# A change to a kernel

A Trainium2 kernel in Tile for eight cores. Each change is traced through the code before it is run; then its result is given, and at the end why.

## The inputs

From the reference program:

~~~python
kernel_name = 'mk_flamingo_gated_d1_seqx_r8_0db9f5'
~~~

The reference program's inputs, by name, type and shape, before any split over the cores:

~~~text
x: bfloat16 [32, 64, 512]
ctx_4096: bfloat16 [32, 64, 512]
g_xattn: bfloat16 [1]
g_ffn: bfloat16 [1]
L0_xattn_Wq: bfloat16 [512, 4096]
L0_xattn_Wk: bfloat16 [512, 512]
L0_xattn_Wv: bfloat16 [512, 512]
L0_xattn_Wo: bfloat16 [4096, 512]
L0_ffn_router_w: bfloat16 [512, 16]
L0_ffn_router_b: bfloat16 [16]
L0_ffn_router_bias: bfloat16 [16]
L0_ffn_ew1: bfloat16 [16, 512, 128]
L0_ffn_eb1: bfloat16 [16, 128]
L0_ffn_ew2: bfloat16 [16, 512, 128]
L0_ffn_eb2: bfloat16 [16, 128]
L0_ffn_ew3: bfloat16 [16, 128, 512]
L0_ffn_eb3: bfloat16 [16, 512]
L0_ffn_sw1: bfloat16 [512, 256]
L0_ffn_sb1: bfloat16 [256]
L0_ffn_sw2: bfloat16 [512, 256]
L0_ffn_sb2: bfloat16 [256]
L0_ffn_sw3: bfloat16 [256, 512]
L0_ffn_sb3: bfloat16 [512]
~~~

## The kernel

This version passes the check below.

~~~python
import math
from concourse import bass, mybir
from concourse.libnrt import (
    PhysicalAddress,
    get_dma_mask_from_physical,
    logical_to_physical_core_id,
)
from concourse.masks import make_identity
BF = mybir.dt.bfloat16
F32 = mybir.dt.float32
ALU = mybir.AluOpType
ACT = mybir.ActivationFunctionType
AX = mybir.AxisListType
D = 512
KT = 4
NB = 4
NG = 4
NH = 8
E = 16
EPS = 1e-5
SCALE = 1.0 / math.sqrt(128.0)
def input_shard_spec():
    ax = ("core_a", "core_b", "hbm")
    return {"x": (ax, None, None), "ctx_4096": (ax, None, None)}
def kernel(tc, ins, outs):
    nc = tc.nc
    ins = {n: v[tuple(slice(None) for _ in v.shape)] for n, v in ins.items()}
    x, ctx = ins["x"], ins["ctx_4096"]
    out = outs[0][:, :, :]
    xf = x.rearrange("(i b) s d -> i (b s) d", i=2)
    cf = ctx.rearrange("(i b) s d -> i (b s) d", i=2)
    outf = out.rearrange("(r i b) s d -> r i (b s) d", r=8, i=2)
    import contextlib
    with contextlib.ExitStack() as st:
        cp = st.enter_context(tc.sbuf_pool(name="const", bufs=1))
        wp = st.enter_context(tc.sbuf_pool(name="work", bufs=3))
        ps = st.enter_context(tc.psum_pool(name="ps", bufs=1))
        st.enter_context(tc.manual_schedule(engines={mybir.EngineType.SP}))
        nc.scalar.preload_act_table_set("exp_and_others")
        ident = cp.tile([128, 128], BF, name="ident")
        make_identity(nc, ident[:])
        mhalf = cp.tile([128, 2], F32, name="mhalf")
        nc.vector.memset(mhalf[:], -0.5)
        warm = cp.tile([128, D], BF, name="warm", tag="warm")
        nc.vector.memset(warm[:], 0.0)
        wps = ps.tile([128, D], F32, name="wps", tag="S", bufs=2)
        for _ in range(11):
            nc.tensor.matmul(wps[:], warm[:, 0:128], warm[:], start=True, stop=True)
        x_sb = cp.tile([128, 2, D], BF, name="x_sb")
        c_sb = cp.tile([128, 2, D], BF, name="c_sb")
        nc.sync.dma_start(out=x_sb[:, 0, :], in_=xf[0])
        nc.scalar.dma_start(out=x_sb[:, 1, :], in_=xf[1])
        nc.sync.dma_start(out=c_sb[:, 0, :], in_=cf[0])
        nc.scalar.dma_start(out=c_sb[:, 1, :], in_=cf[1])
        wk = cp.tile([128, KT, D], BF, name="wk", tag="wk")
        wv = cp.tile([128, KT, D], BF, name="wv")
        wq_d = ins["L0_xattn_Wq"].rearrange("(p k) n -> p k n", k=KT)
        wo_d = ins["L0_xattn_Wo"].rearrange("(g h p) n -> g p h n", g=NG, p=128)
        wqp = [cp.tile([128, 2, KT, NH * 128], BF, name=f"wq{j}", tag=f"wq{j}") for j in range(2)]
        wq = [wqp[g // 2][:, g % 2] for g in range(NG)]
        wo = [cp.tile([128, NH, D], BF, name=f"wo{g}", tag=f"wo{g}") for g in range(NG)]
        def load_q(g):
            nc.sync.dma_start(out=wq[g], in_=wq_d[:, :, g * 1024:(g + 1) * 1024])
        def load_o(g):
            nc.sync.dma_start(out=wo[g][:], in_=wo_d[g])
        nc.sync.dma_start(out=wk[:], in_=ins["L0_xattn_Wk"].rearrange("(p k) n -> p k n", k=KT))
        for z in range(2):
            nc.sync.dma_start(out=wq[0][:, :, z * 512:(z + 1) * 512], in_=wq_d[:, :, z * 512:(z + 1) * 512])
        nc.sync.dma_start(out=wv[:], in_=ins["L0_xattn_Wv"].rearrange("(p k) n -> p k n", k=KT))
        load_q(1)
        brow = cp.tile([128, 2, 128], BF, name="brow")
        nc.gpsimd.memset(brow[:], 0.0)
        nc.sync.dma_start(out=brow[0:16, 0, :], in_=ins["L0_ffn_eb1"])
        nc.sync.dma_start(out=brow[0:16, 1, :], in_=ins["L0_ffn_eb2"])
        srow = cp.tile([128, 2, 256], BF, name="srow")
        nc.gpsimd.memset(srow[:], 0.0)
        nc.sync.dma_start(out=srow[0:1, 0, :], in_=ins["L0_ffn_sb1"].unsqueeze(0))
        nc.sync.dma_start(out=srow[0:1, 1, :], in_=ins["L0_ffn_sb2"].unsqueeze(0))
        b3 = cp.tile([128, D], BF, name="b3")
        nc.gpsimd.memset(b3[:], 0.0)
        nc.sync.dma_start(out=b3[0:16, :], in_=ins["L0_ffn_eb3"])
        nc.sync.dma_start(out=b3[16:17, :], in_=ins["L0_ffn_sb3"].unsqueeze(0))
        rw = cp.tile([128, KT, E], BF, name="rw")
        nc.sync.dma_start(out=rw[:], in_=ins["L0_ffn_router_w"].rearrange("(p k) n -> p k n", k=KT))
        rbb = cp.tile([128, 2, E], BF, name="rbb")
        nc.gpsimd.memset(rbb[:], 0.0)
        nc.sync.dma_start(out=rbb[0:1, 0, :], in_=ins["L0_ffn_router_b"].unsqueeze(0))
        nc.sync.dma_start(out=rbb[:, 1, :], in_=ins["L0_ffn_router_bias"].partition_broadcast(128))
        gg = cp.tile([128, 2], BF, name="gg")
        nc.sync.dma_start(out=gg[:, 0:1], in_=ins["g_xattn"].partition_broadcast(128))
        nc.sync.dma_start(out=gg[:, 1:2], in_=ins["g_ffn"].partition_broadcast(128))
        for g in range(2, NG):
            load_q(g)
        for g in range(NG):
            load_o(g)
        sw1 = cp.tile([128, KT, 256], BF, name="sw1")
        sw2 = cp.tile([128, KT, 256], BF, name="sw2")
        sw3 = cp.tile([128, 2, D], BF, name="sw3")
        nc.sync.dma_start(out=sw1[:], in_=ins["L0_ffn_sw1"].rearrange("(p k) n -> p k n", k=KT))
        nc.sync.dma_start(out=sw2[:], in_=ins["L0_ffn_sw2"].rearrange("(p k) n -> p k n", k=KT))
        nc.sync.dma_start(out=sw3[:], in_=ins["L0_ffn_sw3"].rearrange("(a p) n -> p a n", p=128))
        ew = cp.tile([128, E, 3 * KT, 128], BF, name="ew")
        for q in range(4):
            es = slice(4 * q, 4 * q + 4)
            nc.sync.dma_start(out=ew[:, es, 0:KT, :], in_=ins["L0_ffn_ew1"][es].rearrange("e (p k) n -> p e k n", k=KT))
            nc.sync.dma_start(out=ew[:, es, KT:2 * KT, :], in_=ins["L0_ffn_ew2"][es].rearrange("e (p k) n -> p e k n", k=KT))
            nc.sync.dma_start(out=ew[:, es, 2 * KT:, :], in_=ins["L0_ffn_ew3"][es].rearrange("e p (k n) -> p e k n", k=KT))
        ewf = ew[:].rearrange("p e k n -> p (e k n)")
        NS, NX = 6, 4
        loop = [None]
        def sl_of(n):
            return bass.ds(loop[0], 1) if n == "i" else slice(n, n + 1)
        def ln_stats(srcs, tag):
            n = len(srcs)
            mv = wp.tile([128, n, 2], F32, name=f"mv{tag}")
            for i, s in enumerate(srcs):
                stt = wp.tile([128, 6], F32, name=f"bst{tag}{i}", tag="bst")
                nc.vector.bn_stats(out=stt[:], in_=s)
                nc.vector.bn_aggr(out=mv[:, i, :], in_=stt[:])
            return mv
        def ln_rstd(mv, n, tag):
            rs = wp.tile([128, n], F32, name=f"rs{tag}")
            nc.gpsimd.tensor_scalar_add(rs[:], mv[:, :, 1], EPS)
            nc.gpsimd.tensor_tensor(out=rs[:], in0=rs[:], in1=mhalf[:, 0:n], op=ALU.pow)
            return rs
        def ln_apply(src, dst, mv, rs, i):
            nc.vector.tensor_scalar(out=dst, in0=src, scalar1=mv[:, i, 0:1], scalar2=rs[:, i:i + 1], op0=ALU.subtract, op1=ALU.mult)
        hsT_all = cp.tile([128, KT, NB, 2, 64], BF, name="hsT_all")
        hsT = [hsT_all[:, :, :, z, :] for z in range(2)]
        def transpose_rows(src):
            pt = ps.tile([128, KT, 128], BF, name="pt", tag="T", bufs=2)
            sv = src.rearrange("p (c k) -> p k c", k=KT)
            for k in range(KT):
                nc.tensor.transpose(pt[:, k, :], sv[:, k, :], ident[:])
            return pt
        mvx = ln_stats([x_sb[:, i, :] for i in range(2)], "a")
        rsx = None
        for i in range(2):
            pt = transpose_rows(c_sb[:, i, :])
            (nc.scalar.copy if i == 0 else nc.vector.tensor_copy)(
                hsT[0][:, :, 2 * i:2 * i + 2], pt[:].rearrange("p k (b s) -> p k b s", b=2))
            if i == 0:
                rsx = ln_rstd(mvx, 2, "a")
        xns = []
        for i in range(2):
            xn = wp.tile([128, D], BF, name=f"xn{i}", tag="xn", bufs=2)
            ln_apply(x_sb[:, i, :], xn[:], mvx, rsx, i)
            xns.append(xn)
        for i in range(2):
            pt = transpose_rows(xns[i][:])
            (nc.vector.tensor_copy if i == 0 else nc.scalar.copy)(
                hsT[1][:, :, 2 * i:2 * i + 2], pt[:].rearrange("p k (b s) -> p k b s", b=2))
        kT = [cp.tile([128, NB, 128], BF, name=f"kT{g}") for g in range(NG)]
        vv = [cp.tile([128, D], BF, name=f"vv{b}") for b in range(NB)]
        qT = [[cp.tile([128, 2, NH, 64], BF, name=f"qT{g}_{t}", tag=f"qT{0 if (g, t) == (3, 0) else g}_{t}") for t in range(2)] for g in range(NG)]
        oT = [[cp.tile([128, NH, 128], BF, name=f"oT{g}_{t}") for t in range(2)] for g in range(NG)]
        def k_proj(g, part):
            pk = ps.tile([128, NB, 64], F32, name="pk", tag="Q", bufs=2)
            for k in range(KT):
                nc.tensor.matmul(pk[:], wk[:, k, g * 128:(g + 1) * 128], hsT[part][:, k], start=k == 0, stop=k == KT - 1)
            dst = kT[g][:, :, part * 64:part * 64 + 64]
            if g % 2 == 0:
                nc.vector.tensor_scalar_mul(dst, pk[:], SCALE)
            else:
                nc.scalar.activation(dst, pk[:], ACT.Copy, scale=SCALE)
        def v_proj(b):
            pk = ps.tile([128, D], F32, name="pk", tag="Q", bufs=2)
            for k in range(KT):
                nc.tensor.matmul(pk[:], hsT_all[:, k, b].rearrange("p z s -> p (z s)"), wv[:, k, :], start=k == 0, stop=k == KT - 1)
            nc.vector.tensor_copy(vv[b][:], pk[:])
        def q_proj(g, hp, on_dve=None, t=None):
            bs = slice(0, NB) if t is None else slice(2 * t, 2 * t + 2)
            nb = bs.stop - bs.start
            pq = ps.tile([128, 2, nb, 64], F32, name="pq", tag="Q", bufs=2)
            for hh in range(2):
                h = 2 * hp + hh
                for k in range(KT):
                    nc.tensor.matmul(pq[:, hh], wq[g][:, k, h * 128:(h + 1) * 128], hsT[1][:, k, bs], start=k == 0, stop=k == KT - 1)
            for z in ((0, 1) if t is None else (t,)):
                dst = qT[g][z][:, :, 2 * hp:2 * hp + 2, :].rearrange("p b h s -> p h b s")
                src = pq[:, :, 2 * z:2 * z + 2, :] if t is None else pq[:]
                (nc.vector.tensor_copy if (on_dve if on_dve is not None else z) else nc.scalar.copy)(dst, src)
        po = [ps.tile([128, D], F32, name=f"po{i}", tag="P", bufs=2) for i in range(2)]
        def o_proj(g, t, half):
            for h in range(4 * half, 4 * half + 4):
                nc.tensor.matmul(po[t][:], oT[g][t][:, h, :], wo[g][:, h, :], start=g == 0 and h == 0, stop=g == 3 and h == 7)
        def s_stage(g, b):
            s_ps = ps.tile([128, 4, 128], F32, name="s_ps", tag="S", bufs=2)
            for j in range(4):
                nc.tensor.matmul(s_ps[:, j, :], qT[g][b // 2][:, b % 2, 2 * j:2 * j + 2, :].rearrange("p h s -> p (h s)"), kT[g][:, b, :], start=True, stop=True)
            nm = wp.tile([128, 4], F32, name="nm", tag="nm")
            nc.vector.tensor_reduce(out=nm[:], in_=s_ps[:], axis=AX.X, op=ALU.max, negate=True)
            p_sb = wp.tile([128, 4, 128], BF, name="p_sb", tag="p_sb")
            sm = wp.tile([128, 4], F32, name="sm", tag="sm")
            for j in range(4):
                nc.scalar.activation(p_sb[:, j, :], s_ps[:, j, :], ACT.Exp, bias=nm[:, j:j + 1], scale=1.0, accum_out=sm[:, j:j + 1])
            return p_sb, sm
        def norm_stage(p_sb, sm):
            ri = wp.tile([128, 4], F32, name="ri", tag="ri")
            nc.vector.reciprocal(ri[:], sm[:])
            pn = wp.tile([128, 4, 128], BF, name="pn", tag="pn", bufs=3)
            nc.gpsimd.tensor_mul(pn[:], p_sb[:], ri[:].unsqueeze(2).to_broadcast([128, 4, 128]))
            return pn
        def t_stage(pn):
            t_ps = ps.tile([128, 4, 128], BF, name="t_ps", tag="T", bufs=2)
            for j in range(4):
                nc.tensor.transpose(t_ps[:, j, :], pn[:, j, :], ident[:])
            pT = wp.tile([128, 4, 128], BF, name="pT", tag="pT", bufs=2)
            nc.vector.tensor_copy(pT[:], t_ps[:])
            return pT
        def av_stage(g, b, pT, on_act=False, tag="T"):
            o_ps = ps.tile([128, NH, 64], F32, name="o_ps", tag=tag, bufs=2)
            nc.tensor.matmul(o_ps[:].rearrange("p h s -> p (h s)"), vv[b][:, g * 128:(g + 1) * 128], pT[:].rearrange("p j c -> p (j c)"), start=True, stop=True)
            (nc.scalar.copy if on_act else nc.vector.tensor_copy)(oT[g][b // 2][:, :, b % 2 * 64:b % 2 * 64 + 64], o_ps[:])
        x1 = cp.tile([128, 2, D], F32, name="x1")
        xT = cp.tile([128, 2, KT, 128], BF, name="xT")
        gT = cp.tile([128, 2, 128], BF, name="gT")
        tg = cp.tile([128, 2], F32, name="tg")
        tie_i = cp.tile([128, E], mybir.dt.int32, name="tie_i")
        rbias = cp.tile([128, E], F32, name="rbias")
        g8 = cp.tile([128, 2, 8], F32, name="g8")
        gate = cp.tile([128, 2, E + 1], BF, name="gate")
        tie_f = cp.tile([128, E], F32, name="tie_f")
        keyc = cp.tile([128, E], F32, name="keyc")
        kp = cp.tile([128, 1], F32, name="kp")
        kp_i = cp.tile([128, 1], mybir.dt.int32, name="kp_i")
        ones = cp.tile([128, 128], BF, name="ones")
        mask = cp.tile([128, 2, E], BF, name="mask")
        key = cp.tile([128, 2, 2, E], F32, name="key")
        k16 = cp.tile([128, 2, E], F32, name="k16")
        offs = cp.tile([128, 2, 32], mybir.dt.int32, name="offs")
        hot = cp.tile([128, 2, E], BF, name="hot")
        def gates():
            nc.gpsimd.iota(tie_i[:], pattern=[[1, E]], base=0, channel_multiplier=0)
            nc.vector.tensor_copy(tie_f[:], tie_i[:])
            nc.vector.tensor_scalar_add(keyc[:], tie_f[:], 1.0)
            nc.gpsimd.iota(kp_i[:], pattern=[[1, 1]], base=1, channel_multiplier=1)
            nc.vector.memset(kp[:], -1.0)
            nc.vector.tensor_copy(kp[0:16, :], kp_i[0:16, :])
            nc.gpsimd.memset(gT[:], 0.0)
            nc.gpsimd.memset(ones[:], 1.0)
            nc.scalar.activation(tg[:], gg[:], ACT.Exp, scale=2.0)
            nc.vector.tensor_scalar_add(tg[:], tg[:], 1.0)
            nc.vector.reciprocal(tg[:], tg[:])
            nc.vector.tensor_scalar(out=tg[:], in0=tg[:], scalar1=-2.0, scalar2=1.0, op0=ALU.mult, op1=ALU.add)
            nc.vector.scalar_tensor_tensor(out=rbias[:], in0=tie_f[:], scalar=-5e-7, in1=rbb[:, 1, :], op0=ALU.mult, op1=ALU.add)
            nc.vector.memset(g8[:], -1e30)
            nc.vector.memset(gate[:], 1.0)
        def chain(t, hold=(0, 0)):
            nc.vector.scalar_tensor_tensor(out=x1[:, t, :], in0=po[t][:], scalar=tg[:, 0:1], in1=x_sb[:, t, :], op0=ALU.mult, op1=ALU.add)
            yield
            mv = ln_stats([x1[:, t, :]], f"b{t}")
            yield
            rs = ln_rstd(mv, 1, f"b{t}")
            yield
            xn = wp.tile([128, D], BF, name=f"xm{t}", tag="xn", bufs=2)
            ln_apply(x1[:, t, :], xn[:], mv, rs, 0)
            yield
            for _ in range(hold[0]):
                yield
            pt = transpose_rows(xn[:])
            nc.vector.tensor_copy(xT[:, t], pt[:])
            yield
            lg_ps = ps.tile([128, E], F32, name="lg_ps", tag="T", bufs=2)
            for k in range(KT):
                nc.tensor.matmul(lg_ps[:], xT[:, t, k, :], rw[:, k, :], start=k == 0, stop=False)
            nc.tensor.matmul(lg_ps[:], ones[:], rbb[:, 0, :], start=False, stop=True)
            yield
            nlm = wp.tile([128, 1], F32, name="nlm", tag="nlm")
            nc.vector.tensor_reduce(out=nlm[:], in_=lg_ps[:], axis=AX.X, op=ALU.max, negate=True)
            pe_ = wp.tile([128, E], F32, name="pe_", tag="pe_")
            pse = wp.tile([128, 1], F32, name="pse", tag="pse")
            nc.scalar.activation(pe_[:], lg_ps[:], ACT.Exp, bias=nlm[:], scale=1.0, accum_out=pse[:])
            yield
            pri = wp.tile([128, 1], F32, name="pri", tag="pri")
            nc.vector.reciprocal(pri[:], pse[:])
            yield
            sc = wp.tile([128, E], F32, name="sc", tag="sc")
            nc.vector.scalar_tensor_tensor(out=sc[:], in0=pe_[:], scalar=pri[:], in1=rbias[:], op0=ALU.mult, op1=ALU.add)
            yield
            nc.vector.tensor_reduce(out=g8[:, t, 0:4], in_=sc[:].rearrange("p (a b) -> p a b", b=4), axis=AX.X, op=ALU.max)
            yield
            gs8 = wp.tile([128, 8], F32, name="gs8", tag="gs8")
            nc.vector.max(out=gs8[:], in_=g8[:, t, :])
            yield
            msk = wp.tile([128, 4], F32, name="msk", tag="msk")
            nc.vector.tensor_scalar(out=msk[:], in0=g8[:, t, 0:4], scalar1=gs8[:, 1:2], scalar2=1.0, op0=ALU.is_ge, op1=ALU.subtract)
            yield
            mg = wp.tile([128, E], F32, name="mg", tag="mg")
            nc.vector.scalar_tensor_tensor(
                out=mg[:].rearrange("p (a b) -> p a b", b=4),
                in0=msk[:].unsqueeze(2).to_broadcast([128, 4, 4]), scalar=1e30,
                in1=sc[:].rearrange("p (a b) -> p a b", b=4), op0=ALU.mult, op1=ALU.add)
            yield
            ms8 = wp.tile([128, 8], F32, name="ms8", tag="ms8")
            nc.vector.max(out=ms8[:], in_=mg[:])
            yield
            nc.vector.tensor_scalar(out=mask[:, t, :], in0=mg[:], scalar1=ms8[:, 1:2], scalar2=None, op0=ALU.is_ge)
            yield
            for _ in range(hold[1]):
                yield
            cnt = ps.tile([128, E], F32, name="cnt", tag="QT"[t], bufs=2)
            nc.tensor.matmul(cnt[:], ones[:], mask[:, t, :], start=True, stop=True)
            yield
            nc.vector.scalar_tensor_tensor(out=key[:, t, 0, :], in0=cnt[:], scalar=0.5, in1=keyc[:], op0=ALU.is_ge, op1=ALU.mult)
            yield
            nc.vector.max(out=k16[:, t, 0:8], in_=key[:, t, 0, :])
            yield
            nc.vector.tensor_scalar(out=offs[:, t, 1:9], in0=k16[:, t, 0:8], scalar1=1.0, scalar2=1536.0, op0=ALU.max, op1=ALU.mult)
            if t == 1:
                nc.vector.tensor_tensor(out=offs[:, 1, 0:1], in0=k16[:, 0, NS:NS + 1], in1=k16[:, 1, NS:NS + 1], op=ALU.max)
            nc.vector.tensor_copy(offs[:, t, 21:22], k16[:, t, NS:NS + 1])
            yield
            nc.vector.scalar_tensor_tensor(out=gate[:, t, 0:E], in0=mg[:], scalar=ms8[:, 1:2], in1=sc[:], op0=ALU.is_ge, op1=ALU.mult)
            yield
            nc.vector.scalar_tensor_tensor(out=key[:, t, 1, :], in0=key[:, t, 0, :], scalar=k16[:, t, 7:8], in1=key[:, t, 0, :], op0=ALU.is_lt, op1=ALU.mult)
            yield
            gate_T(t)
            nc.vector.max(out=k16[:, t, 8:16], in_=key[:, t, 1, :])
            yield
            nc.vector.tensor_scalar(out=hot[:, t, :], in0=k16[:, t, :], scalar1=kp[:], scalar2=None, op0=ALU.is_equal)
            yield
            nc.vector.tensor_copy(offs[:, t, 20:21], k16[:, t, NS + NX:NS + NX + 1])
            nc.vector.tensor_scalar(out=offs[:, t, 9:1 + E], in0=k16[:, t, 8:16], scalar1=1.0, scalar2=1536.0, op0=ALU.max, op1=ALU.mult)
            yield
        def gate_T(t):
            gT_ps = ps.tile([17, 128], BF, name="gT_ps", tag="QT"[t], bufs=2)
            nc.tensor.transpose(gT_ps[:], gate[:, t, :], ident[:])
            nc.vector.tensor_copy(gT[0:17, t, :], gT_ps[:])
        nh = [0]
        def block(t, w1, w2, b1, b2, rows, gate_s, w3):
            nh[0] += 1
            hp = ps.tile([128, 2, 128], F32, name="hp", tag="Q" if nh[0] <= 2 else "QT"[nh[0] // 2 % 2], bufs=2)
            for j, (w, bb) in enumerate(((w1, b1), (w2, b2))):
                for k in range(KT):
                    nc.tensor.matmul(hp[:, j, :], w(k), xT[:, t, k, :], start=k == 0, stop=False)
                nc.tensor.matmul(hp[:, j, :], bb, rows, start=False, stop=True)
            th = wp.tile([128, 128], F32, name="th", tag="th", bufs=4)
            nc.scalar.activation(th[:], hp[:, 0, :], ACT.Tanh, scale=0.5)
            yield
            g2 = hp[:, 1, :]
            if gate_s is not None:
                g2 = wp.tile([128, 128], F32, name="g2", tag="g2", bufs=3)[:]
                nc.vector.tensor_mul(g2, hp[:, 1, :], gate_s)
                yield
            sl = wp.tile([128, 128], F32, name="sl", tag="sl", bufs=3)
            nc.vector.scalar_tensor_tensor(out=sl[:], in0=th[:], scalar=1.0, in1=hp[:, 0, :], op0=ALU.add, op1=ALU.mult)
            yield
            hh = wp.tile([128, 128], BF, name="hh", tag="hs" if gate_s is None else "hh", bufs=2 if gate_s is None else 5)
            if gate_s is None:
                nc.vector.scalar_tensor_tensor(out=hh[:], in0=sl[:], scalar=0.5, in1=g2, op0=ALU.mult, op1=ALU.mult)
            else:
                nc.vector.tensor_mul(hh[:], sl[:], g2)
            yield (hh, w3)
        def shared_block(t, a):
            cs = slice(a * 128, a * 128 + 128)
            return block(t, lambda k: sw1[:, k, cs], lambda k: sw2[:, k, cs], srow[:, 0, cs], srow[:, 1, cs], ones[:], None, sw3[:, a, :])
        o1 = [{}, {}]
        def slot_block(t, n, gate_s):
            o = o1[t][n] - 1536
            return block(
                t,
                lambda k: ewf[:, bass.ds(o + k * 128, 128)],
                lambda k: ewf[:, bass.ds(o + (KT + k) * 128, 128)],
                brow[:, 0, :], brow[:, 1, :], hot[:, t, sl_of(n)].to_broadcast([128, 128]),
                gate_s, ewf[:, bass.ds(o + 2 * KT * 128, 512)])
        y = [None, None]
        def down(t, h, w3, first=False):
            nc.tensor.matmul(y[t][:], h, w3, start=first, stop=False)
        gsb = cp.tile([128, 2, NS, 128], BF, name="gsb", tag="wk")
        def gate_bc(t, ns, dst):
            gp = ps.tile([128, len(ns), 128], F32, name="gp", tag="S", bufs=2)
            for z, n in enumerate(ns):
                nc.tensor.matmul(gp[:, z, :], hot[:, t, sl_of(n)].to_broadcast([128, 128]), gT[:, t, :], start=True, stop=True)
            nc.scalar.activation(dst, gp[:], ACT.Copy, scale=0.5)
        def gates_bc(t):
            for i in range(0, NS, 3):
                gate_bc(t, list(range(i, i + 3)), gsb[:, t, i:i + 3, :])
        why = "offsets are built from expert indices 0..15"
        PE_ = [mybir.EngineType.PE]
        def slot_regs(t, n0, n):
            _, v = nc.values_load_multi_w_load_instructions(
                offs[0:1, t, 1 + n0:1 + n0 + n], engines=PE_, min_val=1536, max_val=16 * 1536, skip_runtime_bounds_check_because=why)
            o1[t].update(zip(range(n0, n0 + n), v))
        def one_slot(t, n, gate_s):
            *_, (h, w3) = slot_block(t, n, gate_s)
            nc.tensor.matmul(y[t][:], h[:], w3, start=False, stop=True)
        def overflow_tile(t):
            gx = wp.tile([128, NX, 128], BF, name="gx", tag="gx", bufs=1)
            ns = list(range(NS, NS + NX))
            slot_regs(t, NS, NX)
            gate_bc(t, ns, gx[:])
            for z, n in enumerate(ns):
                one_slot(t, n, gx[:, z, :])
            more = nc.values_load(offs[0:1, t, 20:21], min_val=0, max_val=16, skip_runtime_bounds_check_because=why)
            with tc.If(more > 0):
                with tc.For_i(NS + NX, E, 1) as i:
                    _, (o,) = nc.values_load_multi_w_load_instructions(
                        offs[0:1, t, bass.ds(i + 1, 1)], engines=PE_, min_val=1536, max_val=16 * 1536,
                        skip_runtime_bounds_check_because=why)
                    o1[t]["i"] = o
                    loop[0] = i
                    gs = wp.tile([128, 1, 128], BF, name="gs", tag="gs", bufs=1)
                    gate_bc(t, ["i"], gs[:])
                    one_slot(t, "i", gs[:, 0, :])
        def overflow():
            _, v = nc.values_load_multi_w_load_instructions(
                offs[0:1, 1, 0:1 + NS], min_val=0, max_val=16 * 1536, skip_runtime_bounds_check_because=why)
            o1[1] = dict(enumerate(nc.s_assert_within(r, min_val=1536, max_val=16 * 1536, skip_runtime_bounds_check_because=why) for r in v[1:]))
            with tc.If(v[0] > 0):
                for t in range(2):
                    live = nc.values_load(offs[0:1, t, 21:22], min_val=0, max_val=16, skip_runtime_bounds_check_because=why)
                    with tc.If(live > 0):
                        overflow_tile(t)
        res = [cp.tile([128, D], BF, name=f"res{t}", tag=("warm", "res1")[t]) for t in range(2)]
        rv = [cp.tile([128, 8, w], BF, name=f"rv{z}", tag=g) for z, (w, g) in enumerate(((D, "wq0"), (D // 2, "wq1"), (D // 2, "wo0")))]
        ccs = []
        def bias3(t, start=False):
            nc.tensor.matmul(y[t][:], gT[:, t, :], b3[:], start=start, stop=False)
        ready, n_down = [[], []], [0, 0]
        def down(t, final=False):
            h, w3 = ready[t].pop(0)
            nc.tensor.matmul(y[t][:], h[:], w3, start=n_down[t] == 0, stop=final)
            n_down[t] += 1
        def blk(t, b):
            g = b()
            next(g)
            if ready[t]:
                down(t)
            for r in g:
                if r is not None:
                    ready[t].append(r)
        def run(t, blocks, between, lag, last=False, drain=True, tail=()):
            cur = None
            def steps(g, n):
                for j, r in enumerate(g):
                    between(n, j)
                    if r is not None:
                        ready[t].append(r)
            for n, b in enumerate(blocks):
                g = b()
                next(g)
                while len(ready[t]) > lag:
                    down(t)
                if cur is not None:
                    steps(*cur)
                cur = (g, n)
            for f in tail:
                f()
            steps(*cur)
            while ready[t] and drain:
                down(t, last and len(ready[t]) == 1)
        def open_y(t):
            y[t] = ps.tile([128, D], F32, name=f"y{t}", tag="P", bufs=2)
        def finish_res(t):
            for hs in halves[t]:
                nc.vector.scalar_tensor_tensor(out=res[t][:, hs], in0=y[t][:, hs], scalar=tg[:, 1:2], in1=x1[:, t, hs], op0=ALU.mult, op1=ALU.add)
            nc.sync.dma_start(out=outf[0, t], in_=res[t][:])
        halves = [[slice(0, D)], [slice(0, D // 2), slice(D // 2, D)]]
        def send(t):
            if t == 0:
                ccs.append(st.enter_context(tc.collective(
                    replica_groups=[list(range(8))], shared_outs=[r[:] for r in rv], sems=3)))
            cc = ccs[0]
            for arm in tc.SwitchCoreId([mybir.EngineType.Pool, mybir.EngineType.SP]):
                rank = arm.logical % 8
                if rank == 0 and t == 0:
                    cc.wait_entry_barrier(synchronizes=[r[:] for r in rv])
                if rank != 0:
                    src = arm.pa.phys
                    dst = logical_to_physical_core_id(arm.logical - rank, arm.node_id_4, trn_type="TRN2")
                    mask = get_dma_mask_from_physical(src, dst)
                    pa = PhysicalAddress.from_phys(dst)
                    es = [e for e in range(16) if mask >> e & 1][:8]
                    m = sum(1 << e for e in es)
                for z, hs in enumerate(halves[t]):
                    sem, dstt = cc.sems[t + z], rv[t + z]
                    if rank == 0:
                        cc.wait_inc(sem, 7 * 8, acquire=[dstt[:]])
                        nc.sync.dma_start(out=outf[1:8, t].rearrange("r p d -> p r d")[:, :, hs], in_=dstt[:, 1:8, :])
                    else:
                        cc.remote_dma(dstt[:, rank, :], res[t][:, hs], remote_sem=sem, pid=pa.pnc, routing_id=pa.rid, dma_engine_mask=m)
        def O(g, t):
            return [lambda h=h: o_proj(g, t, h) for h in range(2)]
        def Q(g, ps_, t=None):
            return [lambda p=p: q_proj(g, p, t=t) for p in ps_]
        def V(*bs):
            return [lambda b=b: v_proj(b) for b in bs]
        units = [(g, 2 * t + b) for t in range(2) for g in range(NG) for b in range(2)]
        npump = [(0, 0)] * 10 + [(0, 2), (1, 2), (2, 3), (3, 3), (3, 4), (2, 0)]
        SH0 = [lambda a=a: blk(0, lambda: shared_block(0, a)) for a in range(2)]
        SL0 = [lambda n=n: blk(0, lambda: slot_block(0, n, gsb[:, 0, n, :])) for n in range(NS)]
        fills = [
            (Q(1, (1, 2)), V(0)), (Q(1, (3,)), Q(2, (0,)) + V(1)),
            (Q(2, (1,)), Q(2, (2,))), (Q(2, (3,)), Q(3, (0, 1), 0)),
            (Q(3, (2, 3), 0), O(0, 0)[:1]), ([], O(0, 0)[1:]),
            ([], O(1, 0)), (V(2), []),
            ([], O(2, 0)), (V(3), []),
            ([], O(3, 0)), (Q(3, (0, 1), 1), []),
            (Q(3, (2, 3), 1), O(0, 1)[:1]), ([], O(0, 1)[1:] + SH0[:1]),
            ([], O(1, 1)[:1] + SH0[1:]), ([], O(1, 1)[1:]),
        ]
        for part in range(2):
            for g in range(NG):
                k_proj(g, part)
        for hp in range(4):
            q_proj(0, hp, hp % 2 == 1)
        q_proj(1, 0)
        pns = {}
        side = chain(0)
        for u, (g, b) in enumerate(units):
            pre, post = fills[u]
            def pump(n):
                for _ in range(n):
                    next(side, None)
            if u == 13:
                open_y(0)
            if u >= 2 and not pre:
                pT = t_stage(pns[u - 2])
            sp = s_stage(g, b)
            for f in pre:
                f()
            if u >= 2 and pre:
                pT = t_stage(pns[u - 2])
            pump(npump[u][0])
            for f in post:
                f()
            if u >= 2:
                av_stage(*units[u - 2], pT, on_act=u >= 8 and (u % 2 == 0 or u >= 14), tag="TQ"[u >= 14])
            pns[u] = norm_stage(*sp)
            pump(npump[u][1])
            if u == 8:
                gates()
        ET = mybir.EngineType
        with tc.manual_schedule(engines={ET.PE, ET.Activation, ET.DVE}):
            w2, w3 = O(2, 1), O(3, 1)
            pT = t_stage(pns[14])
            w2[0]()
            av_stage(*units[14], pT, on_act=True, tag="Q")
            pT = t_stage(pns[15])
            w2[1]()
            for _ in side:
                pass
            av_stage(*units[15], pT, tag="Q")
            for f in w3:
                f()
            slot_regs(0, 0, NS)
            gates_bc(0)
            bias3(0)
            c1 = chain(1)
            def pump(k):
                for _ in range(k):
                    next(c1, None)
            pump(3)
            open_y(1)
            plan = [[0, 0, 1], [0, 0, 1], [1, 1, 1], [2, 2, 2], [1, 2, 2], [1, 0, 0]]
            gens = []
            def start_shared():
                bias3(1, start=True)
                n_down[1] = 1
                for a in range(2):
                    gens.append(shared_block(1, a))
                    next(gens[-1])
            run(0, [lambda n=n: slot_block(0, n, gsb[:, 0, n, :]) for n in range(NS)],
                lambda n, j: pump(plan[n][j]), 1, last=True, tail=[start_shared])
            for g in gens:
                for r in g:
                    if r is not None:
                        ready[1].append(r)
                pump(3)
            for _ in c1:
                pass
        overflow()
        with tc.manual_schedule(engines={ET.PE, ET.Activation, ET.DVE}):
            gates_bc(1)
            finish_res(0)
            bias3(1)
        send(0)
        with tc.manual_schedule(engines={ET.PE, ET.Activation, ET.DVE}):
            run(1, [lambda n=n: slot_block(1, n, gsb[:, 1, n, :]) for n in range(NS)],
                lambda n, j: None, 1, last=True)
            finish_res(1)
        send(1)
~~~

## The check

Each version is built for the chip and then run in the instruction-level simulator with its race detector on. The run must end, and the outputs must be finite and agree with the reference within bounds. A version can fail by a data race, a semaphore race, a deadlock, NaN or inf, wrong values, a read of memory that it has not written, or a refusal by the build. The simulator fills memory that was never written with NaN and refuses most reads of bytes that still belong to an earlier tile. Tile gives a tile its slot at its first write; tiles of one tag take their slots in the order in which the code first writes them, while other ready work may be reordered; a deadlock over slots is found when the kernel is built.

## Change 1, to the kernel above

~~~diff
--- before.py
+++ after.py
@@ -301,6 +301,7 @@
                 yield
             cnt = ps.tile([128, E], F32, name="cnt", tag="QT"[t], bufs=2)
             nc.tensor.matmul(cnt[:], ones[:], mask[:, t, :], start=True, stop=True)
+            nc.vector.scalar_tensor_tensor(out=gate[:, t, 0:E], in0=mg[:], scalar=ms8[:, 1:2], in1=sc[:], op0=ALU.is_ge, op1=ALU.mult)
             yield
             nc.vector.scalar_tensor_tensor(out=key[:, t, 0, :], in0=cnt[:], scalar=0.5, in1=keyc[:], op0=ALU.is_ge, op1=ALU.mult)
             yield
@@ -309,61 +310,54 @@
             nc.vector.tensor_scalar(out=offs[:, t, 1:9], in0=k16[:, t, 0:8], scalar1=1.0, scalar2=1536.0, op0=ALU.max, op1=ALU.mult)
             if t == 1:
                 nc.vector.tensor_tensor(out=offs[:, 1, 0:1], in0=k16[:, 0, NS:NS + 1], in1=k16[:, 1, NS:NS + 1], op=ALU.max)
+            yield
+            gate_T(t)
+            nc.vector.tensor_scalar(out=hot[:, t, 0:8], in0=k16[:, t, 0:8], scalar1=kp[:], scalar2=None, op0=ALU.is_equal)
             nc.vector.tensor_copy(offs[:, t, 21:22], k16[:, t, NS:NS + 1])
             yield
-            nc.vector.scalar_tensor_tensor(out=gate[:, t, 0:E], in0=mg[:], scalar=ms8[:, 1:2], in1=sc[:], op0=ALU.is_ge, op1=ALU.mult)
-            yield
+        def more_slots(t):
             nc.vector.scalar_tensor_tensor(out=key[:, t, 1, :], in0=key[:, t, 0, :], scalar=k16[:, t, 7:8], in1=key[:, t, 0, :], op0=ALU.is_lt, op1=ALU.mult)
-            yield
-            gate_T(t)
             nc.vector.max(out=k16[:, t, 8:16], in_=key[:, t, 1, :])
-            yield
-            nc.vector.tensor_scalar(out=hot[:, t, :], in0=k16[:, t, :], scalar1=kp[:], scalar2=None, op0=ALU.is_equal)
-            yield
+            nc.vector.tensor_scalar(out=offs[:, t, 9:1 + E], in0=k16[:, t, 8:16], scalar1=1.0, scalar2=1536.0, op0=ALU.max, op1=ALU.mult)
             nc.vector.tensor_copy(offs[:, t, 20:21], k16[:, t, NS + NX:NS + NX + 1])
-            nc.vector.tensor_scalar(out=offs[:, t, 9:1 + E], in0=k16[:, t, 8:16], scalar1=1.0, scalar2=1536.0, op0=ALU.max, op1=ALU.mult)
-            yield
+            nc.vector.tensor_scalar(out=hot[:, t, 8:16], in0=k16[:, t, 8:16], scalar1=kp[:], scalar2=None, op0=ALU.is_equal)
         def gate_T(t):
             gT_ps = ps.tile([17, 128], BF, name="gT_ps", tag="QT"[t], bufs=2)
             nc.tensor.transpose(gT_ps[:], gate[:, t, :], ident[:])
             nc.vector.tensor_copy(gT[0:17, t, :], gT_ps[:])
-        nh = [0]
-        def block(t, w1, w2, b1, b2, rows, gate_s, w3):
+        nh, htag = [0], ["hh"]
+        def block(t, w1, w2, bias, gate_s, w3):
             nh[0] += 1
             hp = ps.tile([128, 2, 128], F32, name="hp", tag="Q" if nh[0] <= 2 else "QT"[nh[0] // 2 % 2], bufs=2)
-            for j, (w, bb) in enumerate(((w1, b1), (w2, b2))):
+            for j, w in enumerate((w1, w2)):
                 for k in range(KT):
-                    nc.tensor.matmul(hp[:, j, :], w(k), xT[:, t, k, :], start=k == 0, stop=False)
-                nc.tensor.matmul(hp[:, j, :], bb, rows, start=False, stop=True)
+                    nc.tensor.matmul(hp[:, j, :], w(k), xT[:, t, k, :], start=k == 0, stop=k == KT - 1)
             th = wp.tile([128, 128], F32, name="th", tag="th", bufs=4)
-            nc.scalar.activation(th[:], hp[:, 0, :], ACT.Tanh, scale=0.5)
-            yield
-            g2 = hp[:, 1, :]
-            if gate_s is not None:
-                g2 = wp.tile([128, 128], F32, name="g2", tag="g2", bufs=3)[:]
-                nc.vector.tensor_mul(g2, hp[:, 1, :], gate_s)
-                yield
-            sl = wp.tile([128, 128], F32, name="sl", tag="sl", bufs=3)
-            nc.vector.scalar_tensor_tensor(out=sl[:], in0=th[:], scalar=1.0, in1=hp[:, 0, :], op0=ALU.add, op1=ALU.mult)
-            yield
-            hh = wp.tile([128, 128], BF, name="hh", tag="hs" if gate_s is None else "hh", bufs=2 if gate_s is None else 5)
+            nc.scalar.activation(th[:], hp[:, 0, :], ACT.Tanh, bias=bias[0], scale=0.5)
+            yield
+            g2 = wp.tile([128, 128], F32, name="g2", tag="g2", bufs=2)
             if gate_s is None:
-                nc.vector.scalar_tensor_tensor(out=hh[:], in0=sl[:], scalar=0.5, in1=g2, op0=ALU.mult, op1=ALU.mult)
+                nc.vector.tensor_scalar(out=g2[:], in0=hp[:, 1, :], scalar1=bias[2], scalar2=0.5, op0=ALU.add, op1=ALU.mult)
             else:
-                nc.vector.tensor_mul(hh[:], sl[:], g2)
+                nc.vector.scalar_tensor_tensor(out=g2[:], in0=hp[:, 1, :], scalar=bias[2], in1=gate_s, op0=ALU.add, op1=ALU.mult)
+            yield
+            sl = wp.tile([128, 128], F32, name="sl", tag="sl", bufs=2)
+            nc.vector.scalar_tensor_tensor(out=sl[:], in0=hp[:, 0, :], scalar=bias[1], in1=g2[:], op0=ALU.add, op1=ALU.mult)
+            yield
+            hh = wp.tile([128, 128], BF, name="hh", tag="hs" if gate_s is None else htag[0], bufs=4 if htag[0] == "hh" and gate_s is not None else 2)
+            nc.vector.scalar_tensor_tensor(out=hh[:], in0=th[:], scalar=1.0, in1=sl[:], op0=ALU.add, op1=ALU.mult)
             yield (hh, w3)
         def shared_block(t, a):
             cs = slice(a * 128, a * 128 + 128)
-            return block(t, lambda k: sw1[:, k, cs], lambda k: sw2[:, k, cs], srow[:, 0, cs], srow[:, 1, cs], ones[:], None, sw3[:, a, :])
+            return block(t, lambda k: sw1[:, k, cs], lambda k: sw2[:, k, cs], [scol[:, j, a:a + 1] for j in range(3)], None, sw3[:, a, :])
         o1 = [{}, {}]
-        def slot_block(t, n, gate_s):
+        def slot_block(t, n, gate_s, bc, z):
             o = o1[t][n] - 1536
             return block(
                 t,
                 lambda k: ewf[:, bass.ds(o + k * 128, 128)],
                 lambda k: ewf[:, bass.ds(o + (KT + k) * 128, 128)],
-                brow[:, 0, :], brow[:, 1, :], hot[:, t, sl_of(n)].to_broadcast([128, 128]),
-                gate_s, ewf[:, bass.ds(o + 2 * KT * 128, 512)])
+                [bc[:, j, z:z + 1] for j in range(3)], gate_s, ewf[:, bass.ds(o + 2 * KT * 128, 512)])
         y = [None, None]
         def down(t, h, w3, first=False):
             nc.tensor.matmul(y[t][:], h, w3, start=first, stop=False)
@@ -373,7 +367,23 @@
             for z, n in enumerate(ns):
                 nc.tensor.matmul(gp[:, z, :], hot[:, t, sl_of(n)].to_broadcast([128, 128]), gT[:, t, :], start=True, stop=True)
             nc.scalar.activation(dst, gp[:], ACT.Copy, scale=0.5)
+        bcol = [cp.tile([128, 3, NS], F32, name=f"bcol{t}") for t in range(2)]
+        scol = cp.tile([128, 3, 2], F32, name="scol")
+        def bias_cols(t, sl, n, dst):
+            bp = ps.tile([128, 2, n], F32, name="bp", tag="S", bufs=2)
+            for j in range(2):
+                nc.tensor.matmul(bp[:, j, :], brow[:, j, :], hot[:, t, sl], start=True, stop=True)
+            nc.scalar.activation(dst[:, 0, :], bp[:, 0, :], ACT.Copy, scale=0.5)
+            nc.vector.tensor_copy(dst[:, 1:3, :], bp[:])
+        def shared_cols():
+            bp = ps.tile([128, 2, 2], F32, name="bp", tag="S", bufs=2)
+            for j in range(2):
+                for a in range(2):
+                    nc.tensor.matmul(bp[:, j, a:a + 1], srow[:, j, a * 128:a * 128 + 128], ident[:, 0:1], start=True, stop=True)
+            nc.scalar.activation(scol[:, 0, :], bp[:, 0, :], ACT.Copy, scale=0.5)
+            nc.vector.tensor_copy(scol[:, 1:3, :], bp[:])
         def gates_bc(t):
+            bias_cols(t, slice(0, NS), NS, bcol[t])
             for i in range(0, NS, 3):
                 gate_bc(t, list(range(i, i + 3)), gsb[:, t, i:i + 3, :])
         why = "offsets are built from expert indices 0..15"
@@ -382,16 +392,21 @@
             _, v = nc.values_load_multi_w_load_instructions(
                 offs[0:1, t, 1 + n0:1 + n0 + n], engines=PE_, min_val=1536, max_val=16 * 1536, skip_runtime_bounds_check_because=why)
             o1[t].update(zip(range(n0, n0 + n), v))
-        def one_slot(t, n, gate_s):
-            *_, (h, w3) = slot_block(t, n, gate_s)
+        def one_slot(t, n, gate_s, bc, z):
+            htag[0] = "hx"
+            *_, (h, w3) = slot_block(t, n, gate_s, bc, z)
+            htag[0] = "hh"
             nc.tensor.matmul(y[t][:], h[:], w3, start=False, stop=True)
         def overflow_tile(t):
+            more_slots(t)
             gx = wp.tile([128, NX, 128], BF, name="gx", tag="gx", bufs=1)
+            bx = wp.tile([128, 3, NX], F32, name="bx", tag="bx", bufs=1)
             ns = list(range(NS, NS + NX))
             slot_regs(t, NS, NX)
             gate_bc(t, ns, gx[:])
+            bias_cols(t, slice(NS, NS + NX), NX, bx)
             for z, n in enumerate(ns):
-                one_slot(t, n, gx[:, z, :])
+                one_slot(t, n, gx[:, z, :], bx, z)
             more = nc.values_load(offs[0:1, t, 20:21], min_val=0, max_val=16, skip_runtime_bounds_check_because=why)
             with tc.If(more > 0):
                 with tc.For_i(NS + NX, E, 1) as i:
@@ -402,7 +417,9 @@
                     loop[0] = i
                     gs = wp.tile([128, 1, 128], BF, name="gs", tag="gs", bufs=1)
                     gate_bc(t, ["i"], gs[:])
-                    one_slot(t, "i", gs[:, 0, :])
+                    bi = wp.tile([128, 3, 1], F32, name="bi", tag="bi", bufs=1)
+                    bias_cols(t, bass.ds(i, 1), 1, bi)
+                    one_slot(t, "i", gs[:, 0, :], bi, 0)
         def overflow():
             _, v = nc.values_load_multi_w_load_instructions(
                 offs[0:1, 1, 0:1 + NS], min_val=0, max_val=16 * 1536, skip_runtime_bounds_check_because=why)
@@ -487,9 +504,9 @@
         def V(*bs):
             return [lambda b=b: v_proj(b) for b in bs]
         units = [(g, 2 * t + b) for t in range(2) for g in range(NG) for b in range(2)]
-        npump = [(0, 0)] * 10 + [(0, 2), (1, 2), (2, 3), (3, 3), (3, 4), (2, 0)]
+        npump = [(0, 0)] * 10 + [(0, 2), (1, 0), (1, 1), (2, 3), (3, 4), (4, 0)]
         SH0 = [lambda a=a: blk(0, lambda: shared_block(0, a)) for a in range(2)]
-        SL0 = [lambda n=n: blk(0, lambda: slot_block(0, n, gsb[:, 0, n, :])) for n in range(NS)]
+        SL0 = [lambda n=n: blk(0, lambda: slot_block(0, n, gsb[:, 0, n, :], bcol[0], n)) for n in range(NS)]
         fills = [
             (Q(1, (1, 2)), V(0)), (Q(1, (3,)), Q(2, (0,)) + V(1)),
             (Q(2, (1,)), Q(2, (2,))), (Q(2, (3,)), Q(3, (0, 1), 0)),
@@ -497,8 +514,8 @@
             ([], O(1, 0)), (V(2), []),
             ([], O(2, 0)), (V(3), []),
             ([], O(3, 0)), (Q(3, (0, 1), 1), []),
-            (Q(3, (2, 3), 1), O(0, 1)[:1]), ([], O(0, 1)[1:] + SH0[:1]),
-            ([], O(1, 1)[:1] + SH0[1:]), ([], O(1, 1)[1:]),
+            (Q(3, (2, 3), 1), O(0, 1)[:1]), ([], O(0, 1)[1:]),
+            ([], O(1, 1)[:1] + SH0[:1]), ([], O(1, 1)[1:]),
         ]
         for part in range(2):
             for g in range(NG):
@@ -531,17 +548,19 @@
             pump(npump[u][1])
             if u == 8:
                 gates()
+                shared_cols()
         ET = mybir.EngineType
         with tc.manual_schedule(engines={ET.PE, ET.Activation, ET.DVE}):
             w2, w3 = O(2, 1), O(3, 1)
             pT = t_stage(pns[14])
-            w2[0]()
+            SH0[1]()
             av_stage(*units[14], pT, on_act=True, tag="Q")
             pT = t_stage(pns[15])
-            w2[1]()
+            w2[0]()
             for _ in side:
                 pass
             av_stage(*units[15], pT, tag="Q")
+            w2[1]()
             for f in w3:
                 f()
             slot_regs(0, 0, NS)
@@ -553,7 +572,7 @@
                     next(c1, None)
             pump(3)
             open_y(1)
-            plan = [[0, 0, 1], [0, 0, 1], [1, 1, 1], [2, 2, 2], [1, 2, 2], [1, 0, 0]]
+            plan = [[0, 0, 1], [0, 0, 1], [1, 1, 1], [2, 2, 2], [1, 1, 2], [1, 0, 0]]
             gens = []
             def start_shared():
                 bias3(1, start=True)
@@ -561,8 +580,10 @@
                 for a in range(2):
                     gens.append(shared_block(1, a))
                     next(gens[-1])
-            run(0, [lambda n=n: slot_block(0, n, gsb[:, 0, n, :]) for n in range(NS)],
-                lambda n, j: pump(plan[n][j]), 1, last=True, tail=[start_shared])
+                while ready[0]:
+                    down(0)
+            run(0, [lambda n=n: slot_block(0, n, gsb[:, 0, n, :], bcol[0], n) for n in range(NS)],
+                lambda n, j: pump(plan[n][j]), 1, drain=False, tail=[start_shared])
             for g in gens:
                 for r in g:
                     if r is not None:
@@ -572,12 +593,13 @@
                 pass
         overflow()
         with tc.manual_schedule(engines={ET.PE, ET.Activation, ET.DVE}):
+            down(0, True)
             gates_bc(1)
             finish_res(0)
             bias3(1)
         send(0)
         with tc.manual_schedule(engines={ET.PE, ET.Activation, ET.DVE}):
-            run(1, [lambda n=n: slot_block(1, n, gsb[:, 1, n, :]) for n in range(NS)],
+            run(1, [lambda n=n: slot_block(1, n, gsb[:, 1, n, :], bcol[1], n) for n in range(NS)],
                 lambda n, j: None, 1, last=True)
             finish_res(1)
         send(1)
~~~

### Trace

1. Hunks in order.
- `chain`: the `gate` op moves beside `cnt`. `gate_T` and `hot[:, t, 0:8]` share one step. The remaining ops go to `more_slots`.
- `block`: bias matmuls are dropped and biases become `[128,1]` operands. `g2` and `sl` take 2 buffers. `hh` takes 4, or 2 under tag "hx".
- New `bcol`, `scol`, `bias_cols`, `shared_cols` (PSUM tag S), plus `bx` and `bi`.
- `one_slot` takes the columns; `overflow_tile` makes them and calls `more_slots`.
- `npump`, `fills` and `plan` change; `SH0[1]` moves into the tail, with the `w2` order.
- `start_shared` drains `ready[0]`; `drain=False`; `down(0, True)` comes after `overflow()`.

2. Bias algebra. In `matmul(bp[:, j, :], brow[:, j, :], hot[:, t, sl])`, lhsT is [128,128] and rhs is [128,6]. The output at (m, slot) is the sum over p of brow[p,j,m]·hot[p,slot]. `hot` is 1 where k16 equals kp = p+1, so this is the chosen expert's bias for feature m, or 0 for an empty slot. `hp` has features on partitions, so a per-partition column is the right form. `dst[:,0]` = b1/2, `dst[:,1]` = b1, `dst[:,2]` = b2.
 tanh(0.5·hp0 + b1/2) uses bias[0]; g2 = (hp1+b2)·gate/2 uses bias[2]; sl = (hp0+b1)·g2 uses bias[1]; hh = (th+1)·sl. This is the old formula. In the shared case `scalar2=0.5` supplies the half.

3. `shared_cols`: rhs `ident[:, 0:1]` selects row 0 of `srow`, whose other rows were zeroed by memset; the result is sb[m]. Four single matmuls with `start=True` share one bank. Does each start wipe the others? The Trainium skill says `first_mm` clears status bits, not data, over the bank. None of the four accumulates later, so the columns stay.

4. Operand rules. Tanh takes an fp32 `[128,1]` SBUF bias. The DVE ops that read `hp` have it as their one PSUM tensor input, at most an SBUF second tensor and a pointer scalar; all start at partition 0. The copy `dst[:, 1:3, :]` from `bp[:]` matches at [128,2,n]. ACT and DVE both read the bank of `bp`; the tile framework orders two engines on one bank. The dynamic `bass.ds(i,1)` on `hot` is [128,1], legal as a moving operand.

5. Is `scol` written before the first `shared_block`? `shared_cols()` runs at u=8; `SH0[0]` is in u=14's post list. `bcol[0]` is written in `gates_bc(0)` before `run(0)`; `bcol[1]` in `gates_bc(1)` before `run(1)`; `bx` and `bi` just before their `one_slot`.

6. Chain steps: x1=1, stats 2, rstd 3, apply 4, xT 5, lg 6, exp 7, pri 8, sc 9, g8 10, gs8 11, msk 12, mg 13, ms8 14, mask 15, cnt+gate 16, key 17, max 18, offs 19, gate_T+hot 20. Chain 0 stands at 2 after u=10, 3 after u=11, 5 after u=12, 10 after u=13, 13 before u=14's post list. `SH0[0]` therefore finds `xT[0]` written. u=14 ends at 17 and u=15 reaches 20 and finishes. `slot_regs(0, 0, NS)` reads offs 1..6, written at 19.

7. Chain 1: `pump(3)`, then the plan adds 1, 1, 3, 6, 4 to reach 18 before the tail, where `xT[1]` is ready. A `block` yields th, g2, sl, hh; after the first `next`, j runs 0..2, which fits three-entry plan rows. `bias3(1, start=True)` in the tail reads `gT[:, 1]`. Would the bias be added twice, given the second `bias3(1)`? `gate_T(1)` is step 20 and only 18 are done, so the first read sees the zeros of `nc.gpsimd.memset(gT[:], 0.0)`. The second adds the true bias once.

8. PSUM slots, tag T, in manual order. nh=3 (slot 0) has finished its reads when pt comes at step 5. nh=6 then lg (step 6, read at 7); nh=7 takes lg's slot while nh=6 lives. cnt at step 16 comes in slot 4's j=1, after nh=6 was read; step 17 reads cnt. nh=10 follows; `gT_ps` at step 20 finds cnt released. Tag Q: nh=4, 5, 8, 9, each with an earlier tile already consumed. Around the move: SH0[0], av12, cnt, gT_ps, av13, SH0[1], av14, av15, each with its readers before the tile two later. No wait points forward.

9. SBUF slots. `g2` and `sl` are created and consumed within one block's `steps`, so at most one is unfinished. `th`: slot 5 and both shared blocks make 3 of 4. Ready list 0: [hs1], [hs1,hh0], then down at n=2 gives [hh0,hh1], and so on to [hh3,hh4] at the tail. `start_shared` empties it; `steps(5)` leaves [hh5]. hh needs 3 of 4. `hs`: both t=0 tiles are consumed by n=2, before the t=1 pair. Overflow uses "hx", so a live hh5 cannot block it; `htag` is set before the generator is exhausted and restored afterwards. Space: savings 512+512+256 = 1280 bytes; additions 512 + 144 + 24 + 72 + 12 = 764 bytes.

10. y[0]: `open_y(0)` at u=13. The first `down` is in `SH0[1]()` with `n_down[0]` 0, so start=True; `bias3(0)` comes later with start=False. Its slot is po[0], whose reader is chain step 1. The overflow matmuls use start=False, so they add to the running sum. `down(0, True)` then adds hh5, and `finish_res(0)` reads after it. hh5's `w3` holds a register offset used across the `If`; the o1[1] registers are likewise used after it, and nothing in `overflow` rewrites slot 5 of t=0. Register counts are not printed.

11. Overflow reads: offs 7..8 from step 19, 9..10 from `more_slots`; offs 20 and 11..16 likewise, and `hot` 8..15. All precede their loads inside the `If`. `live` reads offs 21, written at step 20. With no overflow, `k16[8:16]`, `key[:, t, 1]` and `hot[8:16]` stay unread.

12. Moved `w2[1]` after av15: `O(2,1)` needs units 12 and 13, whose av ran at u=14 and u=15; `w3` follows av15. Both hold.

13. Weighing: no fault was found. The riskiest new access is hh5's delayed `down(0, True)` across the runtime `If`; the separate "hx" tag and start=False close it. The remaining doubt is register pressure on PE, which the printed lines do not show. The forecast is a pass.

Verdict before the run: it passes the check (chance of passing: 86 in 100).

### Result

The version passed the check.

## Why change 1 passed

A near version deadlocked:

~~~text
concourse.bass_interp.DeadlockException: Deadlock detected!
Tile hh_1473 (needed by I-1422, BassTileConditionalBlock from kernel.py::425) is waiting for a slot of tag 'hh' (without tag= or offset=, a tile's tag is its name) of pool 'work' (bufs=5); only 1 of that tag's slots is held (by hh_1383), but this control-flow block can't start until as many are free as its body uses.
If the tiles on a line above must be live at the same time, raise bufs= for their tag or give some of them another tag.
Core 0, ins I-1741, InstMatmult from kernel.py::438 deadlocked waiting for instruction I-1529, InstMatmult from kernel.py::397 to start in instruction I-1741
[cut]
~~~

From that version to this one:

~~~diff
--- before.py
+++ after.py
@@ -326,5 +326,5 @@
             nc.tensor.transpose(gT_ps[:], gate[:, t, :], ident[:])
             nc.vector.tensor_copy(gT[0:17, t, :], gT_ps[:])
-        nh = [0]
+        nh, htag = [0], ["hh"]
         def block(t, w1, w2, bias, gate_s, w3):
             nh[0] += 1
@@ -345,5 +345,5 @@
             nc.vector.scalar_tensor_tensor(out=sl[:], in0=hp[:, 0, :], scalar=bias[1], in1=g2[:], op0=ALU.add, op1=ALU.mult)
             yield
-            hh = wp.tile([128, 128], BF, name="hh", tag="hs" if gate_s is None else "hh", bufs=2 if gate_s is None else 5)
+            hh = wp.tile([128, 128], BF, name="hh", tag="hs" if gate_s is None else htag[0], bufs=4 if htag[0] == "hh" and gate_s is not None else 2)
             nc.vector.scalar_tensor_tensor(out=hh[:], in0=th[:], scalar=1.0, in1=sl[:], op0=ALU.add, op1=ALU.mult)
             yield (hh, w3)
@@ -394,5 +394,7 @@
             o1[t].update(zip(range(n0, n0 + n), v))
         def one_slot(t, n, gate_s, bc, z):
+            htag[0] = "hx"
             *_, (h, w3) = slot_block(t, n, gate_s, bc, z)
+            htag[0] = "hh"
             nc.tensor.matmul(y[t][:], h[:], w3, start=False, stop=True)
         def overflow_tile(t):
~~~

The riskiest place is the last expert tile of row tile 0. `run(..., drain=False)` leaves it in `ready[0]`, and only `down(0, True)`, placed after `overflow()`, reads it. The tile therefore stays live across the runtime `If`.

The near version's message gives the rule: a control-flow block cannot start until as many slots of a tag are free as its body uses. There `one_slot` took its `hh` from the same tag 'hh', with bufs=5. `overflow_tile` makes four such blocks per row tile (NX = 4) and one more in its loop, and one held slot of the five is enough to stop the block, so its body claims all five slots. hh_1383, likely the deferred tile, held one. Its matmul (likely I-1741) came after the block, and the block waited for its slot: a cycle.

Here `htag[0] = "hx"` is set before the generator is exhausted, so that the `hh` line takes tag "hx" with 2 buffers; then `htag[0] = "hh"` restores it. `one_slot` runs only under `overflow()`, and no "hx" tile lives outside it. The "hs" pair of row tile 1 also stays live across the `If`, but the body writes no "hs" tile. The reads of every earlier `th`, `g2` and `sl` tile come before it. The cycle was found while building, so nothing of the near version reached a chip.

The trace in hindsight. The forecast was right. Step 9 decided it: "a live hh5 cannot block it" names the tag split, and step 13 ranks the same access first, although the reservation rule itself appears only in the message. Step 9 is false in two numbers. The first is "hh needs 3 of 4". Each `run` iteration calls `down` until one tile is left before `steps` adds the next, so at most two "hh" tiles are live: [hh0,hh1] through [hh3,hh4], then hh5 alone. The second is the 72 bytes for `bx`: its shape is [128, 3, NX] with NX = 4, so its data take 3 × 4 × 4 = 48 bytes, and the additions before padding are 740 bytes, not 764. Both conclusions stand.

The recounts of the chain (18 steps at the tail), the tags by `nh`, and the 1280 bytes saved hold. The pass settles the doubt left open in steps 10 and 13, register pressure on PE, for this build only.

To carry over. When a change keeps a tile unread across a runtime `If`, check whether the body first writes tiles of the same tag: for such tiles, as the message puts it, the block can't start until as many slots of that tag are free as its body uses, so one held slot can stop it although the others are free.
